# A change to a kernel

A Trainium2 kernel in raw Bass. Each change is traced through the code before it is run; then its result is given, and at the end why.

## The inputs

From the reference program:

~~~python
kernel_name = 'mk_seq_preln_d1_jaxref_r4_3d0f44'
_drawn_inputs = setup_inputs
def setup_inputs(seed: int=0):
    np.random.seed(seed)
    _w = jnp.asarray
    def _L0_attn_setup():
        import jax, jax.numpy as jnp
        import numpy as np
        HIDDEN = 1024
        NUM_HEADS = 32
        HEAD_DIM = HIDDEN // NUM_HEADS
        def _fp8_roundtrip(x):
            return x.astype(jnp.float8_e4m3fn).astype(jnp.float32)
        key = jax.random.key(seed)
        ks = jax.random.split(key, 10)
        B, S = (2, 1024)
        hidden_states = jax.random.normal(ks[0], (B, S, HIDDEN), dtype=jnp.float32)
        scale = 0.02
        def lin(kw, kb):
            w = jax.random.normal(kw, (HIDDEN, HIDDEN), dtype=jnp.float32) * scale
            b = jax.random.normal(kb, (HIDDEN,), dtype=jnp.float32) * scale
            return (w, b)
        wq, bq = lin(ks[1], ks[2])
        wk, bk = lin(ks[3], ks[4])
        wv, bv = lin(ks[5], ks[6])
        wl, bl = lin(ks[7], ks[8])
        wq, bq = (_fp8_roundtrip(wq), _fp8_roundtrip(bq))
        wk, bk = (_fp8_roundtrip(wk), _fp8_roundtrip(bk))
        wv, bv = (_fp8_roundtrip(wv), _fp8_roundtrip(bv))
        return {'hidden_states': hidden_states, 'wq': wq, 'bq': bq, 'wk': wk, 'bk': bk, 'wv': wv, 'bv': bv, 'wl': wl, 'bl': bl}
    _L0_attn_in = _L0_attn_setup()
    def _L0_ffn_setup():
        import jax, jax.numpy as jnp
        import numpy as np
        B, S, D_IN, D_OUT = (2, 512, 1024, 1024)
        E, K, R = (8, 2, 16)
        SCALING = 32.0 / 16.0
        key = jax.random.key(seed)
        ks = jax.random.split(key, 6)
        x = jax.random.normal(ks[0], (B, S, D_IN), dtype=jnp.float32)
        gate_w = jax.random.normal(ks[1], (E, D_IN), dtype=jnp.float32) * 0.02
        base_w = jax.random.normal(ks[2], (D_OUT, D_IN), dtype=jnp.float32) * 0.02
        base_b = jax.random.normal(ks[3], (D_OUT,), dtype=jnp.float32) * 0.02
        lora_A = jax.random.normal(ks[4], (E, R, D_IN), dtype=jnp.float32) * 0.02
        lora_B = jax.random.normal(ks[5], (E, D_OUT, R), dtype=jnp.float32) * 0.02
        return {'x': x, 'gate_w': gate_w, 'base_w': base_w, 'base_b': base_b, 'lora_A': lora_A, 'lora_B': lora_B}
    _L0_ffn_in = _L0_ffn_setup()
    _d = {'L0_attn_hidden_states': _L0_attn_in['hidden_states'], 'L0_attn_wq': _L0_attn_in['wq'], 'L0_attn_bq': _L0_attn_in['bq'], 'L0_attn_wk': _L0_attn_in['wk'], 'L0_attn_bk': _L0_attn_in['bk'], 'L0_attn_wv': _L0_attn_in['wv'], 'L0_attn_bv': _L0_attn_in['bv'], 'L0_attn_wl': _L0_attn_in['wl'], 'L0_attn_bl': _L0_attn_in['bl'], 'L0_ffn_gate_w': _L0_ffn_in['gate_w'], 'L0_ffn_base_w': _L0_ffn_in['base_w'], 'L0_ffn_base_b': _L0_ffn_in['base_b'], 'L0_ffn_lora_A': _L0_ffn_in['lora_A'], 'L0_ffn_lora_B': _L0_ffn_in['lora_B']}
    _x0 = _d['L0_attn_hidden_states']
    _d['L0_attn_hidden_states'] = jax.random.normal(jax.random.fold_in(jax.random.key(seed), 1), (2, 2048, 1024), dtype=_x0.dtype)
    del _x0
    return _d
def setup_inputs(seed=0):
    import zlib
    import numpy as np
    out = dict(_drawn_inputs(seed))
    spreads = {}
    factors = {'L0_attn_bq': 31.796, 'L0_attn_bk': 25.72, 'L0_attn_bv': 8.0, 'L0_ffn_base_b': 3.589}
    for name, (base, spread) in spreads.items():
        noise = np.random.default_rng([zlib.crc32(name.encode()), seed]).standard_normal(out[name].shape)
        drawn = base * np.exp(spread * noise) if base else spread * noise
        out[name] = jnp.asarray(drawn.astype(out[name].dtype))
    for name, factor in factors.items():
        out[name] = (out[name] * factor).astype(out[name].dtype)
    return out
~~~

## The kernel

This version passes the check below. Parts that the changes do not touch are left out, as marked.

~~~python
from contextlib import ExitStack
import concourse.bass as bass
from concourse import mybir
P = 128
QD = 32
NQ = P // QD
HID = 1024
HEADS = 32
HD = HID // HEADS
assert HD == QD and HEADS == QD
KC = HID // P
HALF = 512
NB = HID // HALF
EXPERTS = 8
RANK = 16
ER = EXPERTS * RANK
AG = ER + EXPERTS
LORA_SCALING = 32.0 / 16.0
LN_EPS = 1e-5
X_SCALE_EXP = 8
W_SCALE_EXP = 14
# ... lines 22 to 24 left out
AX = mybir.AxisListType
F32 = mybir.dt.float32
F16 = mybir.dt.float16
I32 = mybir.dt.int32
U32 = mybir.dt.uint32
RMAX = bass.bass_isa.ReduceOp.max
GROUPS = ("k", "q", "v", "base")
def block_kernel(nc, x, wT, agT, lora_b, biases, out):
    T = x.shape[0] // P
    with ExitStack() as ctx:
        def sb(name, shape, dt=F32):
            return ctx.enter_context(nc.sbuf_tensor(name, shape, dt))
        def ps(name, shape, dt=F32):
            return ctx.enter_context(nc.psum_tensor(name, shape, dt))
        def sem(name):
            return ctx.enter_context(nc.semaphore(name))
        w_hi = {g: sb(f"w_hi_{g}", [P, KC, HID], F16) for g in GROUPS}
        w_lo = {g: sb(f"w_lo_{g}", [P, KC, HID], F16) for g in GROUPS}
        ag_hi = sb("ag_hi", [P, KC, AG], F16)
        ag_lo = sb("ag_lo", [P, KC, AG], F16)
        lora_up = sb("lora_up", [P, HID])
        bias = {g: sb(f"bias_{g}", [P, HID]) for g in GROUPS}
        ident = sb("ident", [P, P])
        expert_no = sb("expert_no", [P, EXPERTS])
        eps = sb("eps", [P, 1])
# ... lines 50 to 56 stand in the diff
        w_exp = sb("w_exp", [P, NG], I32)
        w_scale_bits = sb("w_scale_bits", [P, NG], I32)
        w_undo_bits = sb("w_undo_bits", [P, NG], I32)
        w_scale = w_scale_bits[:, :].bitcast(F32)
        w_undo = w_undo_bits[:, :].bitcast(F32)
        lora_scale0 = sb("lora_scale0", [P, 1])
        lora_scale = sb("lora_scale", [P, 1])
        block_diag_len = QD * P
        work = sb("work", [P, block_diag_len + 9 * HID])
        at = [0]
        def carve(n):
# ... lines 68 to 85 stand in the diff
        x2_lo = sb("x2_lo", [P, KC, P], F16)
        low = sb("low", [P, ER])
        low_t = sb("low_t", [P, P])
        stats = sb("stats", [P, 2, 2, 6])
        mv = sb("mv", [P, 2, 2])
        var = sb("var", [P, 2])
        root_var = sb("root_var", [P, 2])
        rstd = sb("rstd", [P, 2])
        top = sb("top", [P, QD])
        den = sb("den", [P, QD])
        inv = sb("inv", [P, QD])
        logits = sb("logits", [P, EXPERTS])
# ... lines 98 to 105 left out
        hot1 = sb("hot1", [P, EXPERTS])
        hot2 = sb("hot2", [P, EXPERTS])
        w_full = sb("w_full", [P, EXPERTS])
        acc = [ps(f"acc{i}", [P, HALF]) for i in range(3)]
        turn_ps = ps("turn_ps", [P, HID])
        attn_ps = ps("attn_ps", [P, HID])
        low_ps = ps("low_ps", [P, HALF])
        w_loaded = [sem(f"w_loaded{k}") for k in range(KC)]
        ag_loaded = sem("ag_loaded")
# ... lines 115 to 126 stand in the diff
        ld_loaded = sem("ld_loaded")
        res_loaded = sem("res_loaded")
        y_stored = sem("y_stored")
        mv1 = sem("mv1")
        var1 = sem("var1")
        root1 = sem("root1")
        rstd1 = sem("rstd1")
        xn1_ready = sem("xn1_ready")
        xt_done = sem("xt_done")
        xhi_ready = sem("xhi_ready")
        xlo_ready = sem("xlo_ready")
        k_acc = sem("k_acc")
        q_acc = sem("q_acc")
        v_acc = sem("v_acc")
        k_biased = sem("k_biased")
        q_biased = sem("q_biased")
        v_biased = sem("v_biased")
        kt_ready = sem("kt_ready")
        qt_ready = sem("qt_ready")
        vt_ready = sem("vt_ready")
        qdiag_ready = sem("qdiag_ready")
        vdiag_ready = sem("vdiag_ready")
        scored = sem("scored")
# ... lines 150 to 155 left out
        pt_ready = sem("pt_ready")
        ctx_acc = sem("ctx_acc")
        ctx_turned = sem("ctx_turned")
        x1_ready = sem("x1_ready")
        mv2 = sem("mv2")
        var2 = sem("var2")
        root2 = sem("root2")
        rstd2 = sem("rstd2")
        xn2_ready = sem("xn2_ready")
        x1_biased = sem("x1_biased")
        x2t_done = sem("x2t_done")
        x2hi_ready = sem("x2hi_ready")
        x2lo_ready = sem("x2lo_ready")
        ag_acc = sem("ag_acc")
# ... lines 170 to 177 left out
        hots_ready = sem("hots_ready")
        full_ready = sem("full_ready")
        low_ready = sem("low_ready")
        low_turned = sem("low_turned")
        lowt_ready = sem("lowt_ready")
# ... lines 183 to 188 stand in the diff
        def pipeline(eng, step, tail):
            step(0, prev=False, nxt=True)
            with eng.Fori(1, T - 1) as t:
                step(t, prev=True, nxt=True)
            step(T - 1, prev=True, nxt=False)
# ... lines 194 to 231 stand in the diff
                                    pattern=[[-1, P]], channel_multiplier=1).then_inc(consts_set, 1)
            for e in range(EXPERTS):
                nc.gpsimd.memset(expert_no[:, e:e + 1], float(e)).then_inc(consts_set, 1)
# ... lines 235 to 276 stand in the diff
                    c = KC // 2
                    nc.scalar.copy(dst[:, h * c:(h + 1) * c, :],
# ... lines 279 to 289 stand in the diff
                nc.scalar.activation(e2[:, :], gap[:, :], ACT.Exp).then_inc(e2_ready, 1)
# ... lines 291 to 322 stand in the diff
                                        ALU.max).then_inc(scale_step, 1)
                dve.wait_ge(scale_step, 2 * j + 1)
# ... lines 325 to 367 stand in the diff
                dve.drain()
                nc.vector.bn_aggr(mv[:, i, :], stats[:, i, :, :].rearrange("p a b -> p (a b)")).then_inc(mean_ready, 1)
            def normalise(t, i, src, rstd_ready, ready):
                dve.wait_ge(rstd_ready, t + 1)
                nc.vector.tensor_scalar(xn, src, mv[:, i, 0:1], rstd[:, i:i + 1], ALU.subtract,
                                        ALU.mult).then_inc(ready, 1)
            def rows_lo(t, dst, hi, hi_ready, ready):
                c = KC // 2
                for h in range(2):
                    dve.wait_ge(hi_ready, 2 * t + h + 1)
                    nc.vector.tensor_tensor(dst[:, h * c:(h + 1) * c, :],
                                            turn_ps[:, h * HALF:(h + 1) * HALF].rearrange("p (k n) -> p k n", k=c),
                                            hi[:, h * c:(h + 1) * c, :], ALU.subtract).then_inc(ready, 1)
            def add_bias(t, n, g, j, bank, acc_done, biased):
                dve.wait_ge(acc_done, 2 * t + n + 1)
                s = slice(n * HALF, (n + 1) * HALF)
                nc.vector.scalar_tensor_tensor(out=ev[:, s], in0=acc[bank][:, :], scalar=w_undo[:, j:j + 1],
                                               in1=bias[g][:, s], op0=ALU.mult, op1=ALU.add).then_inc(biased, 1)
            ev_heads = ev.rearrange("p (h d) -> p h d", h=HEADS)
            dve.wait_ge(ld_loaded, 16)
# ... lines 388 to 393 stand in the diff
                                        ALU.mult)
                dve.drain()
                nc.vector.max(best[:, :], logits[:, :]).then_inc(best_ready, 1)
                dve.wait_ge(best_ready, p + 1)
                nc.vector.tensor_tensor(gap[:, :], best[:, 1:2], best[:, 0:1], ALU.subtract).then_inc(gap_ready, 1)
                nc.vector.max_index(best_at[:, :], best[:, :], logits[:, :]).then_inc(best_found, 1)
# ... lines 400 to 402 left out
                nc.vector.tensor_scalar(e_sum[:, :], e2[:, :], 1.0, None, ALU.add).then_inc(e_summed, 1)
# ... lines 404 to 406 left out
                nc.vector.tensor_tensor(w2[:, :], e2[:, :], w1[:, :], ALU.mult).then_inc(w2_ready, 1)
                dve.wait_ge(no_ready, p + 1)
                nc.vector.tensor_scalar(hot1[:, :], expert_no[:, :], best_no[:, 0:1], w1[:, 0:1], ALU.is_equal,
                                        ALU.mult).then_inc(hots_ready, 1)
                dve.wait_ge(w2_ready, p + 1)
                nc.vector.tensor_scalar(hot2[:, :], expert_no[:, :], best_no[:, 1:2], w2[:, 0:1], ALU.is_equal,
                                        ALU.mult).then_inc(hots_ready, 1)
                dve.wait_ge(hots_ready, 2 * p + 2)
                nc.vector.tensor_tensor(w_full[:, :], hot1[:, :], hot2[:, :], ALU.add).then_inc(full_ready, 1)
                dve.wait_ge(full_ready, p + 1)
                nc.vector.scalar_tensor_tensor(
                    out=low[:, :].rearrange("p (e r) -> p e r", e=EXPERTS),
                    in0=acc[0][:, 0:ER].rearrange("p (e r) -> p e r", e=EXPERTS), scalar=lora_scale[:, 0:1],
                    in1=w_full[:, :].unsqueeze(2).to_broadcast([P, EXPERTS, RANK]),
                    op0=ALU.mult, op1=ALU.mult).then_inc(low_ready, 1)
            def finish(p, n):
                s = slice(n * HALF, (n + 1) * HALF)
                if n == 0:
                    dve.wait_ge(x1_biased, p + 1)
# ... lines 426 to 473 stand in the diff
                nc.vector.reciprocal(inv[:, :], den[:, :]).then_inc(inv_ready, 1)
                dve.wait_ge(inv_ready, t + 1)
                nc.vector.tensor_tensor(s3, s3, inv[:, :].unsqueeze(2).to_broadcast([P, QD, QD]),
                                        ALU.mult).then_inc(prob_ready, 1)
                dve.wait_ge(prob_ready, t + 1)
                if prev:
# ... lines 480 to 601 stand in the diff
    import concourse.bacc as bacc
    from concourse.bass_utils import run_bass_kernel_spmd
    def get(name):
        return np.asarray(inputs[name])
    x = get("L0_attn_hidden_states")
    B, S, D = x.shape
    arrays = {
        "x_dram": x.reshape(B * S, D),
        "wT_dram": np.stack([get("L0_attn_wk").T, get("L0_attn_wq").T, get("L0_attn_wv").T,
                             get("L0_ffn_base_w").T]),
        "agT_dram": np.concatenate([get("L0_ffn_lora_A").reshape(ER, D).T, get("L0_ffn_gate_w").T], axis=1),
# ... lines 613 to 623 left out
~~~

## The check

Each version is built for the chip and then run in the instruction-level simulator with its race detector on. The run must end, and the outputs must be finite and agree with the reference within bounds. A version can fail by a data race, a semaphore race, a deadlock, NaN or inf, wrong values, a read of memory that it has not written, or a refusal by the build. The simulator fills memory that was never written with NaN and refuses most reads of bytes that still belong to an earlier tile. The race detector takes semaphore waits and drains, with what follows from them, as order. Queue order serves between TensorE's matmuls and transposes, except in the row-tile case below; on another engine it does not order a compute instruction's write after an earlier compute instruction's read, whatever the distance. It also counts as data races, when nothing orders them, two engines on one PSUM bank and 32-partition quadrant, reads included; two matmuls from different row tiles of one tiling mode into one bank and quadrant; and two Pool instructions in which different Q7 cores both read or both write the same 16 partitions, the cores being counted from each operand's start partition. A wait on an engine's compute instruction covers its earlier compute instructions. Most reads of SBUF or PSUM bytes last written under another tensor's name are refused, padding included.

## Change 1, to the kernel above

~~~diff
--- before.py
+++ after.py
@@ -50,7 +50,7 @@
         pow_half = sb("pow_half", [P, 1])
         x_scale = sb("x_scale", [P, 1])
         NG = len(GROUPS) + 1
-        w_chunk_max = sb("w_chunk_max", [P, NG, KC])
+        w_chunk_sum = sb("w_chunk_sum", [P, NG, KC])
         w_part_max = sb("w_part_max", [P, NG])
         w_max = sb("w_max", [P, NG])
         w_clamped = sb("w_clamped", [P, NG])
@@ -68,18 +68,26 @@
             at[0] += n
             return work[:, at[0] - n:at[0]]
         stage = work[:, 0:KC * HID].rearrange("p (k n) -> p k n", k=KC)
-        ag_stage = work[:, KC * HID:KC * HID + KC * AG].rearrange("p (k n) -> p k n", k=KC)
+        ag_stage = work[:, 0:KC * AG].rearrange("p (k n) -> p k n", k=KC)
+        AG_CHUNKS = -(-KC * AG // HID)
+        diag = carve(block_diag_len).rearrange("p (t c) -> p t c", t=QD)
+        res = carve(HID)
+        x1 = carve(HID)
+        soft = carve(HID)
+        pt = carve(HID)
+        assert at[0] == KC * HID
         ld = carve(HID)
         xn = carve(HID)
-        res = carve(HID)
-        x1 = carve(HID)
         ev = carve(HID)
         kt = carve(HID)
         turned = carve(HID)
-        soft = carve(HID)
-        pt = carve(HID)
         y = kt
-        diag = carve(block_diag_len).rearrange("p (t c) -> p t c", t=QD)
+        lo_bits = sb("lo_bits", [P, 3])
+        lo_float = sb("lo_float", [P, 1])
+        lo_flag = sb("lo_flag", [P, 1])
+        lo_flag_all = sb("lo_flag_all", [P, 1])
+        lo_flag_int = sb("lo_flag_int", [P, 1], I32)
+        turned3 = turned.rearrange("p (t c) -> p t c", t=QD)
         x_hi = sb("x_hi", [P, KC, P], F16)
         x_lo = sb("x_lo", [P, KC, P], F16)
         x2_hi = sb("x2_hi", [P, KC, P], F16)
@@ -115,12 +123,18 @@
         const_loaded = sem("const_loaded")
         ident_zero = sem("ident_zero")
         consts_set = sem("consts_set")
-        max_chunk = sem("max_chunk")
+        sum_chunk = sem("sum_chunk")
         max_part = sem("max_part")
         max_all = sem("max_all")
         scale_step = sem("scale_step")
         scale_ready = sem("scale_ready")
-        w_hi_done = sem("w_hi_done")
+        undo_ready = sem("undo_ready")
+        w_hi_act = sem("w_hi_act")
+        w_hi_dve = sem("w_hi_dve")
+        lo_step = sem("lo_step")
+        lo_flagged = sem("lo_flagged")
+        lo_reduced = sem("lo_reduced")
+        flag_ready = sem("flag_ready")
         w_lo_done = sem("w_lo_done")
         diag_zero = sem("diag_zero")
         lora_scaled = sem("lora_scaled")
@@ -183,6 +197,7 @@
         base_acc = sem("base_acc")
         base_free = sem("base_free")
         block = ctx.enter_context(nc.Block())
+        ACT_HI = 5
         n_split = NG * KC
         def rows(ap, t):
             return ap[bass.ds(t * P, P), :]
@@ -194,38 +209,47 @@
             tail(T)
         @block.sync
         def _(sp):
+            sp.dma_start(ld, rows(x, 0)).then_inc(ld_loaded, 16)
             for j in range(len(GROUPS)):
                 for k in range(KC):
                     if j:
-                        sp.wait_ge(w_hi_done, (j - 1) * KC + k + 1)
                         sp.wait_ge(w_lo_done, (j - 1) * KC + k + 1)
                     sp.dma_start(stage[:, k, :], wT[j, k * P:(k + 1) * P, :]).then_inc(w_loaded[k], 16)
                 if j == 0:
-                    sp.dma_start(ag_stage, agT.rearrange("(k p) n -> p k n", p=P)).then_inc(ag_loaded, 16)
-                    sp.dma_start(lora_up[:, :], lora_b).then_inc(const_loaded, 16)
                     for b, g in enumerate(GROUPS):
                         sp.dma_start(bias[g][:, :], biases[b:b + 1, :].to_broadcast([P, HID])).then_inc(
                             const_loaded, 16)
-            sp.wait_ge(w_hi_done, n_split)
+                    sp.dma_start(lora_up[:, :], lora_b).then_inc(const_loaded, 16)
+                    sp.wait_ge(xn1_ready, 1)
+                    sp.dma_start(ld, rows(x, 1)).then_inc(ld_loaded, 16)
+            sp.wait_ge(w_lo_done, (len(GROUPS) - 1) * KC + AG_CHUNKS)
+            sp.dma_start(ag_stage, agT.rearrange("(k p) n -> p k n", p=P)).then_inc(ag_loaded, 16)
             sp.wait_ge(w_lo_done, n_split)
-            sp.dma_start(ld, rows(x, 0)).then_inc(ld_loaded, 16)
             sp.dma_start(res, rows(x, 0)).then_inc(res_loaded, 16)
             def store(p):
                 sp.wait_ge(base_free, 2 * p + 4)
                 sp.dma_start(rows(out, p), y).then_inc(y_stored, 16)
             def step(t, prev, nxt):
-                if nxt:
+                if prev and nxt:
                     sp.wait_ge(xn1_ready, t + 1)
                     sp.dma_start(ld, rows(x, t + 1)).then_inc(ld_loaded, 16)
                 if prev:
+                    sp.wait_ge(x1_ready, t)
+                    sp.dma_start(res, rows(x, t)).then_inc(res_loaded, 16)
                     store(t - 1)
-                if nxt:
-                    sp.wait_ge(x1_ready, t + 1)
-                    sp.dma_start(res, rows(x, t + 1)).then_inc(res_loaded, 16)
             pipeline(sp, step, lambda t: store(t - 1))
             sp.wait_ge(y_stored, 16 * T)
         @block.gpsimd
         def _(pool):
+            def root(t, i, mv_ready, var_ready, root_ready, rstd_ready):
+                pool.wait_ge(mv_ready, t + 1)
+                nc.gpsimd.tensor_tensor(var[:, i:i + 1], mv[:, i, 1:2], eps[:, :], ALU.add).then_inc(var_ready, 1)
+                pool.wait_ge(var_ready, t + 1)
+                nc.gpsimd.tensor_tensor(root_var[:, i:i + 1], var[:, i:i + 1], pow_half[:, :],
+                                        ALU.pow).then_inc(root_ready, 1)
+                pool.wait_ge(root_ready, t + 1)
+                nc.gpsimd.tensor_tensor(rstd[:, i:i + 1], root_var[:, i:i + 1], x_scale[:, :],
+                                        ALU.mult).then_inc(rstd_ready, 1)
             nc.gpsimd.memset(ident[:, :], 0.0).then_inc(ident_zero, 1)
             pool.wait_ge(ident_zero, 1)
             nc.gpsimd.affine_select(out=ident[:, :], in_=ident[:, :], compare_op=ALU.not_equal, fill=1.0, base=0,
@@ -235,42 +259,61 @@
             nc.gpsimd.memset(eps[:, :], LN_EPS).then_inc(consts_set, 1)
             nc.gpsimd.memset(pow_half[:, :], -0.5).then_inc(consts_set, 1)
             nc.gpsimd.memset(x_scale[:, :], 2.0 ** X_SCALE_EXP).then_inc(consts_set, 1)
+            pool.wait_ge(consts_set, EXPERTS + 4)
+            root(0, 0, mv1, var1, root1, rstd1)
             for j in range(NG):
                 pool.wait_ge(max_part, j + 1)
                 nc.gpsimd.partition_all_reduce(w_max[:, j:j + 1], w_part_max[:, j:j + 1], P, RMAX).then_inc(max_all, 1)
-            pool.wait_ge(w_hi_done, n_split)
             pool.wait_ge(w_lo_done, n_split)
             nc.gpsimd.memset(diag, 0.0).then_inc(diag_zero, 1)
-            pool.wait_ge(consts_set, EXPERTS + 4)
-            def root(t, i, mv_ready, var_ready, root_ready, rstd_ready):
-                pool.wait_ge(mv_ready, t + 1)
-                nc.gpsimd.tensor_tensor(var[:, i:i + 1], mv[:, i, 1:2], eps[:, :], ALU.add).then_inc(var_ready, 1)
-                pool.wait_ge(var_ready, t + 1)
-                nc.gpsimd.tensor_tensor(root_var[:, i:i + 1], var[:, i:i + 1], pow_half[:, :],
-                                        ALU.pow).then_inc(root_ready, 1)
-                pool.wait_ge(root_ready, t + 1)
-                nc.gpsimd.tensor_tensor(rstd[:, i:i + 1], root_var[:, i:i + 1], x_scale[:, :],
-                                        ALU.mult).then_inc(rstd_ready, 1)
-            root(0, 0, mv1, var1, root1, rstd1)
             pool.wait_ge(const_loaded, 16 * (len(GROUPS) + 1))
+            def norm2(p):
+                root(p, 1, mv2, var2, root2, rstd2)
+            def base_bias(p):
+                pool.wait_ge(xn2_ready, p + 1)
+                nc.gpsimd.tensor_tensor(x1, x1, bias["base"][:, :], ALU.add).then_inc(x1_biased, 1)
+            def spread(ready):
+                for g in (2, 3):
+                    s = slice(g * QD, (g + 1) * QD)
+                    nc.gpsimd.tensor_copy(diag[s, :, s], turned3[s, :, :]).then_inc(ready, 1)
+                    pool.drain()
             def step(t, prev, nxt):
                 if nxt:
+                    pool.wait_ge(xn1_ready, t + 1)
                     root(t + 1, 0, mv1, var1, root1, rstd1)
-                root(t, 1, mv2, var2, root2, rstd2)
-                pool.wait_ge(xn2_ready, t + 1)
-                nc.gpsimd.tensor_tensor(x1, x1, bias["base"][:, :], ALU.add).then_inc(x1_biased, 1)
-            pipeline(pool, step, lambda t: None)
+                if prev:
+                    norm2(t - 1)
+                pool.drain()
+                pool.wait_ge(diag_zero, 1)
+                pool.wait_ge(qt_ready, t + 1)
+                if prev:
+                    pool.wait_ge(ctx_acc, t)
+                spread(qdiag_ready)
+                if prev:
+                    base_bias(t - 1)
+                else:
+                    pool.wait_ge(lo_flagged, 1)
+                    nc.gpsimd.partition_all_reduce(lo_flag_all[:, :], lo_flag[:, :], P, RMAX).then_inc(lo_reduced, 1)
+                pool.drain()
+                pool.wait_ge(diag_zero, 1)
+                pool.wait_ge(vt_ready, t + 1)
+                pool.wait_ge(scored, t + 1)
+                spread(vdiag_ready)
+            def tail(t):
+                norm2(t - 1)
+                base_bias(t - 1)
+            pipeline(pool, step, tail)
         @block.scalar
         def _(act):
-            def split_hi(dst, src, j):
-                nc.scalar.activation(dst, src, ACT.Copy, scale=w_scale[:, j:j + 1]).then_inc(w_hi_done, 1)
-            for j, g in enumerate(GROUPS):
+            def prepare(j, staged, hi, loaded, count):
+                for k in range(KC):
+                    act.wait_ge(loaded[k], count)
+                    nc.scalar.activation(hi[:, k, :], staged[:, k, :], ACT.Abs,
+                                         accum_out=w_chunk_sum[:, j, k:k + 1]).then_inc(sum_chunk, 1)
                 act.wait_ge(scale_ready, j + 1)
-                for k in range(KC):
-                    split_hi(w_hi[g][:, k, :], stage[:, k, :], j)
-            act.wait_ge(scale_ready, NG)
-            for k in range(KC):
-                split_hi(ag_hi[:, k, :], ag_stage[:, k, :], NG - 1)
+                for k in range(ACT_HI):
+                    nc.scalar.activation(hi[:, k, :], staged[:, k, :], ACT.Copy,
+                                         scale=w_scale[:, j:j + 1]).then_inc(w_hi_act, 1)
             def rows_hi(t, dst, done, ready):
                 for h in range(2):
                     act.wait_ge(done, 2 * t + h + 1)
@@ -279,11 +322,13 @@
                                    turn_ps[:, h * HALF:(h + 1) * HALF].rearrange("p (k n) -> p k n", k=c)
                                    ).then_inc(ready, 1)
             def spread(ready):
-                src = turned.rearrange("p (t c) -> p t c", t=QD)
-                for g in range(NQ):
+                for g in (0, 1):
                     s = slice(g * QD, (g + 1) * QD)
-                    nc.scalar.copy(diag[s, :, s], src[s, :, :]).then_inc(ready, 1)
+                    nc.scalar.copy(diag[s, :, s], turned3[s, :, :]).then_inc(ready, 1)
             rows_hi(0, x_hi, xt_done, xhi_ready)
+            for j, g in enumerate(GROUPS):
+                prepare(j, stage, w_hi[g], w_loaded, 16 * (j + 1))
+            prepare(NG - 1, ag_stage, ag_hi, [ag_loaded] * KC, 16)
             act.wait_ge(diag_zero, 1)
             def gate_exp(p):
                 act.wait_ge(gap_ready, p + 1)
@@ -291,32 +336,36 @@
             def low_copy(p):
                 act.wait_ge(low_turned, p + 1)
                 nc.scalar.copy(low_t[:, :], low_ps[:, 0:P]).then_inc(lowt_ready, 1)
-            def dense_side(p):
-                rows_hi(p, x2_hi, x2t_done, x2hi_ready)
-                gate_exp(p)
-                low_copy(p)
             def step(t, prev, nxt):
-                if prev:
-                    dense_side(t - 1)
                 act.wait_ge(qt_ready, t + 1)
                 if prev:
                     act.wait_ge(ctx_acc, t)
                 spread(qdiag_ready)
+                if prev:
+                    rows_hi(t - 1, x2_hi, x2t_done, x2hi_ready)
+                    gate_exp(t - 1)
                 if nxt:
                     act.wait_ge(v_acc, 2 * t + 2)
                     rows_hi(t + 1, x_hi, xt_done, xhi_ready)
+                if prev:
+                    low_copy(t - 1)
                 act.wait_ge(shifted, t + 1)
                 nc.scalar.activation(soft, soft, ACT.Exp, scale=SCORE_SCALE).then_inc(exped, 1)
                 act.wait_ge(vt_ready, t + 1)
                 act.wait_ge(scored, t + 1)
                 spread(vdiag_ready)
-            pipeline(act, step, lambda t: dense_side(t - 1))
+            def tail(t):
+                rows_hi(t - 1, x2_hi, x2t_done, x2hi_ready)
+                gate_exp(t - 1)
+                low_copy(t - 1)
+            pipeline(act, step, tail)
         @block.vector
         def _(dve):
             nc.vector.memset(low[:, :], 0.0).then_inc(base_free, 2)
-            def scales(j):
-                dve.wait_ge(max_chunk, sum(chunks[:j + 1]))
-                nc.vector.tensor_reduce(w_part_max[:, j:j + 1], w_chunk_max[:, j, 0:chunks[j]], AX.X,
+            nc.vector.memset(logits[:, :], 0.0).then_inc(y_stored, 16)
+            def prepare(j, staged, hi, lo):
+                dve.wait_ge(sum_chunk, KC * (j + 1))
+                nc.vector.tensor_reduce(w_part_max[:, j:j + 1], w_chunk_sum[:, j, :], AX.X,
                                         ALU.max).then_inc(max_part, 1)
                 dve.wait_ge(max_all, j + 1)
                 nc.vector.tensor_scalar(w_clamped[:, j:j + 1], w_max[:, j:j + 1], 2.0 ** -90, None,
@@ -325,43 +374,47 @@
                 nc.vector.tensor_single_scalar(w_exp[:, j:j + 1], w_clamped[:, j:j + 1].bitcast(I32), 0x7F800000,
                                                ALU.bitwise_and).then_inc(scale_step, 1)
                 dve.wait_ge(scale_step, 2 * j + 2)
+                nc.vector.tensor_scalar(w_scale_bits[:, j:j + 1], w_exp[:, j:j + 1], -1.0,
+                                        float((W_SCALE_EXP + 254) << 23), ALU.mult, ALU.add).then_inc(scale_ready, 1)
                 nc.vector.tensor_scalar(w_undo_bits[:, j:j + 1], w_exp[:, j:j + 1],
                                         float((W_SCALE_EXP + X_SCALE_EXP) << 23), None, ALU.subtract
                                         ).then_inc(undo_ready, 1)
-                nc.vector.tensor_scalar(w_scale_bits[:, j:j + 1], w_exp[:, j:j + 1], -1.0,
-                                        float((W_SCALE_EXP + 254) << 23), ALU.mult, ALU.add).then_inc(scale_ready, 1)
-            undo_ready = sem("undo_ready")
-            chunks = [KC] * len(GROUPS) + [1]
-            def split_lo(dst, src, hi, j):
-                nc.vector.scalar_tensor_tensor(out=dst, in0=src, scalar=w_scale[:, j:j + 1], in1=hi,
-                                               op0=ALU.mult, op1=ALU.subtract).then_inc(w_lo_done, 1)
-            for j, g in enumerate(GROUPS):
+                dve.wait_ge(scale_ready, j + 1)
+                for k in range(ACT_HI, KC):
+                    nc.vector.tensor_scalar(hi[:, k, :], staged[:, k, :], w_scale[:, j:j + 1], None,
+                                            ALU.mult).then_inc(w_hi_dve, 1)
                 for k in range(KC):
-                    dve.wait_ge(w_loaded[k], 16 * (j + 1))
-                    nc.vector.tensor_reduce(w_chunk_max[:, j, k:k + 1], stage[:, k, :], AX.X, ALU.max,
-                                            apply_absolute_value=True).then_inc(max_chunk, 1)
-                scales(j)
-                if j == len(GROUPS) - 1:
-                    dve.wait_ge(ag_loaded, 16)
-                    nc.vector.tensor_reduce(w_chunk_max[:, NG - 1, 0:1], ag_stage, AX.XY, ALU.max,
-                                            apply_absolute_value=True).then_inc(max_chunk, 1)
-                    scales(NG - 1)
-                for k in range(KC):
-                    dve.wait_ge(w_hi_done, j * KC + k + 1)
-                    dve.wait_ge(scale_ready, j + 1)
-                    split_lo(w_lo[g][:, k, :], stage[:, k, :], w_hi[g][:, k, :], j)
-            for k in range(KC):
-                dve.wait_ge(w_hi_done, len(GROUPS) * KC + k + 1)
-                split_lo(ag_lo[:, k, :], ag_stage[:, k, :], ag_hi[:, k, :], NG - 1)
-            dve.wait_ge(undo_ready, NG)
-            nc.vector.tensor_tensor(lora_scale0[:, :], w_undo[:, NG - 1:NG], w_scale[:, NG - 2:NG - 1],
-                                    ALU.mult).then_inc(lora_scaled, 1)
-            dve.wait_ge(lora_scaled, 1)
-            nc.vector.tensor_scalar(lora_scale[:, :], lora_scale0[:, :], 2.0 ** X_SCALE_EXP * LORA_SCALING, None,
-                                    ALU.mult).then_inc(lora_scaled, 1)
-            dve.wait_ge(lora_scaled, 2)
-            dve.wait_ge(const_loaded, 16 * (len(GROUPS) + 1))
-            dve.wait_ge(consts_set, EXPERTS + 4)
+                    if k < ACT_HI:
+                        dve.wait_ge(w_hi_act, j * ACT_HI + k + 1)
+                    else:
+                        dve.wait_ge(w_hi_dve, j * (KC - ACT_HI) + k - ACT_HI + 1)
+                    nc.vector.scalar_tensor_tensor(out=lo[:, k, :], in0=staged[:, k, :],
+                                                   scalar=w_scale[:, j:j + 1], in1=hi[:, k, :], op0=ALU.mult,
+                                                   op1=ALU.subtract).then_inc(w_lo_done, 1)
+            def prepare_group(g):
+                j = GROUPS.index(g)
+                prepare(j, stage, w_hi[g], w_lo[g])
+            def prepare_experts():
+                prepare(NG - 1, ag_stage, ag_hi, ag_lo)
+                dve.wait_ge(undo_ready, NG)
+                nc.vector.tensor_tensor(lora_scale0[:, :], w_undo[:, NG - 1:NG], w_scale[:, NG - 2:NG - 1],
+                                        ALU.mult).then_inc(lora_scaled, 1)
+                dve.wait_ge(lora_scaled, 1)
+                nc.vector.tensor_scalar(lora_scale[:, :], lora_scale0[:, :], 2.0 ** X_SCALE_EXP * LORA_SCALING,
+                                        None, ALU.mult).then_inc(lora_scaled, 1)
+                dve.wait_ge(lora_scaled, 2)
+            def flag_low_parts():
+                for j, g in enumerate(("k", "q", "v")):
+                    nc.vector.tensor_reduce(lo_bits[:, j:j + 1],
+                                            w_lo[g][:, :, :].rearrange("p k n -> p (k n)").bitcast(I32), AX.X,
+                                            ALU.max, apply_absolute_value=True).then_inc(lo_step, 1)
+                dve.wait_ge(lo_step, 3)
+                nc.vector.tensor_reduce(lo_float[:, :], lo_bits[:, :], AX.X, ALU.max).then_inc(lo_step, 1)
+                dve.wait_ge(lo_step, 4)
+                nc.vector.tensor_scalar(lo_flag[:, :], lo_float[:, :], 0.0, None, ALU.not_equal).then_inc(lo_flagged, 1)
+            def publish_flag():
+                dve.wait_ge(lo_reduced, 1)
+                nc.vector.tensor_copy(lo_flag_int[:, :], lo_flag_all[:, :]).then_inc(flag_ready, 1)
             def ln_stats(i, src, mean_ready):
                 for h in range(2):
                     nc.vector.bn_stats(stats[:, i, h, :], src[:, h * HALF:(h + 1) * HALF])
@@ -388,6 +441,10 @@
             ln_stats(0, ld, mv1)
             normalise(0, 0, ld, rstd1, xn1_ready)
             rows_lo(0, x_lo, x_hi, xhi_ready, xlo_ready)
+            prepare_group("k")
+            prepare_group("q")
+            dve.wait_ge(const_loaded, 16 * (len(GROUPS) + 1))
+            dve.wait_ge(consts_set, EXPERTS + 4)
             def gating(p):
                 dve.wait_ge(ag_acc, p + 1)
                 nc.vector.tensor_scalar(logits[:, :], acc[0][:, ER:AG], w_undo[:, NG - 1:NG], None,
@@ -426,48 +483,76 @@
                 dve.wait_ge(base_acc, 2 * p + n + 1)
                 nc.vector.scalar_tensor_tensor(out=y[:, s], in0=acc[1 + n][:, :], scalar=w_undo[:, NG - 2:NG - 1],
                                                in1=x1[:, s], op0=ALU.mult, op1=ALU.add).then_inc(base_free, 1)
+            def attention_end(p):
+                dve.wait_ge(ctx_acc, p + 1)
+                nc.vector.transpose(ev_heads, attn_ps[:, :].rearrange("p (t h) -> p h t", t=QD)
+                                    ).then_inc(ctx_turned, 1)
+                dve.wait_ge(ctx_turned, p + 1)
+                dve.wait_ge(res_loaded, 16 * (p + 1))
+                dve.wait_ge(base_free, 2 * p + 2)
+                nc.vector.tensor_tensor(x1, ev, res, ALU.add).then_inc(x1_ready, 1)
+                dve.wait_ge(x1_ready, p + 1)
+            def norm2(p):
+                dve.wait_ge(xt_done, 2 * p + 2)
+                normalise(p, 1, x1, rstd2, xn2_ready)
             def step(t, prev, nxt):
                 add_bias(t, 0, "k", 0, 0, k_acc, k_biased)
-                add_bias(t, 1, "k", 0, 1, k_acc, k_biased)
                 if nxt:
                     dve.wait_ge(ld_loaded, 16 * (t + 2))
                     ln_stats(0, ld, mv1)
+                add_bias(t, 1, "k", 0, 1, k_acc, k_biased)
                 dve.wait_ge(k_biased, 2 * t + 2)
+                if prev:
+                    dve.wait_ge(y_stored, 16 * t)
                 nc.vector.transpose(kt.rearrange("p (t h) -> p h t", t=QD), ev_heads).then_inc(kt_ready, 1)
+                dve.wait_ge(kt_ready, t + 1)
+                if prev:
+                    attention_end(t - 1)
+                else:
+                    prepare_group("v")
+                add_bias(t, 0, "q", 1, 2, q_acc, q_biased)
+                if prev:
+                    ln_stats(1, x1, mv2)
+                add_bias(t, 1, "q", 1, 0, q_acc, q_biased)
+                dve.wait_ge(q_biased, 2 * t + 2)
+                if prev:
+                    dve.wait_ge(vdiag_ready, NQ * t)
+                nc.vector.transpose(turned.rearrange("p (t h) -> p h t", t=QD), ev_heads).then_inc(qt_ready, 1)
+                if prev:
+                    norm2(t - 1)
+                else:
+                    prepare_group("base")
+                    prepare_experts()
+                dve.wait_ge(qt_ready, t + 1)
+                add_bias(t, 0, "v", 2, 1, v_acc, v_biased)
                 if prev:
                     rows_lo(t - 1, x2_lo, x2_hi, x2hi_ready, x2lo_ready)
                 if nxt:
                     if prev:
                         dve.wait_ge(x2t_done, 2 * t)
                     normalise(t + 1, 0, ld, rstd1, xn1_ready)
-                dve.wait_ge(kt_ready, t + 1)
-                add_bias(t, 0, "q", 1, 2, q_acc, q_biased)
-                if prev:
-                    gating(t - 1)
-                add_bias(t, 1, "q", 1, 1, q_acc, q_biased)
-                dve.wait_ge(q_biased, 2 * t + 2)
-                if prev:
-                    dve.wait_ge(vdiag_ready, NQ * t)
-                nc.vector.transpose(turned.rearrange("p (t h) -> p h t", t=QD), ev_heads).then_inc(qt_ready, 1)
-                dve.wait_ge(qt_ready, t + 1)
-                add_bias(t, 0, "v", 2, 2, v_acc, v_biased)
-                add_bias(t, 1, "v", 2, 0, v_acc, v_biased)
+                add_bias(t, 1, "v", 2, 2, v_acc, v_biased)
                 dve.wait_ge(v_biased, 2 * t + 2)
                 dve.wait_ge(qdiag_ready, NQ * (t + 1))
                 nc.vector.transpose(turned.rearrange("p (t d) -> p d t", t=QD),
                                     ev.rearrange("p (h d) -> p d h", h=HEADS)).then_inc(vt_ready, 1)
+                dve.wait_ge(vt_ready, t + 1)
+                if prev:
+                    gating(t - 1)
                 if nxt:
                     dve.wait_ge(v_acc, 2 * t + 2)
                     rows_lo(t + 1, x_lo, x_hi, xhi_ready, xlo_ready)
+                if not prev:
+                    flag_low_parts()
                 dve.wait_ge(scored, t + 1)
                 scores = attn_ps[:, :].rearrange("p (t c) -> p t c", t=QD)
                 s3 = soft.rearrange("p (t c) -> p t c", t=QD)
                 nc.vector.tensor_reduce(top[:, :], scores, AX.X, ALU.max).then_inc(top_ready, 1)
                 dve.wait_ge(top_ready, t + 1)
-                if prev:
-                    dve.wait_ge(pt_ready, t)
                 nc.vector.tensor_tensor(s3, scores, top[:, :].unsqueeze(2).to_broadcast([P, QD, QD]),
                                         ALU.subtract).then_inc(shifted, 1)
+                if prev:
+                    finish(t - 1, 0)
                 dve.wait_ge(exped, t + 1)
                 nc.vector.tensor_reduce(den[:, :], s3, AX.X, ALU.add).then_inc(den_ready, 1)
                 dve.wait_ge(den_ready, t + 1)
@@ -480,122 +565,151 @@
                     dve.wait_ge(ctx_acc, t)
                 nc.vector.transpose(pt, soft).then_inc(pt_ready, 1)
                 if prev:
-                    finish(t - 1, 0)
                     finish(t - 1, 1)
-                dve.wait_ge(vt_ready, t + 1)
-                dve.wait_ge(ctx_acc, t + 1)
-                nc.vector.transpose(ev_heads, attn_ps[:, :].rearrange("p (t h) -> p h t", t=QD)
-                                    ).then_inc(ctx_turned, 1)
-                dve.wait_ge(ctx_turned, t + 1)
-                dve.wait_ge(res_loaded, 16 * (t + 1))
-                if prev:
-                    dve.wait_ge(base_free, 2 * t + 2)
-                nc.vector.tensor_tensor(x1, ev, res, ALU.add).then_inc(x1_ready, 1)
-                dve.wait_ge(x1_ready, t + 1)
+                else:
+                    publish_flag()
+                dve.wait_ge(pt_ready, t + 1)
+            def tail(t):
+                attention_end(t - 1)
                 ln_stats(1, x1, mv2)
-                if nxt:
-                    dve.wait_ge(xt_done, 2 * t + 4)
-                normalise(t, 1, x1, rstd2, xn2_ready)
-                if prev:
-                    dve.wait_ge(y_stored, 16 * t)
-            def tail(t):
+                norm2(t - 1)
                 rows_lo(t - 1, x2_lo, x2_hi, x2hi_ready, x2lo_ready)
                 gating(t - 1)
+                dve.wait_ge(y_stored, 16 * t)
                 finish(t - 1, 0)
                 finish(t - 1, 1)
             pipeline(dve, step, tail)
         @block.tensor
         def _(pe):
             pe.wait_ge(consts_set, EXPERTS + 4)
-            pe.wait_ge(w_hi_done, n_split)
-            pe.wait_ge(w_lo_done, n_split)
-            pe.wait_ge(const_loaded, 16 * (len(GROUPS) + 1))
             def turn_rows(t, xn_ready, done):
                 pe.wait_ge(xn_ready, t + 1)
                 for k in range(KC):
                     mm = nc.tensor.transpose(turn_ps[:, k * P:(k + 1) * P], xn[:, k * P:(k + 1) * P], ident[:, :])
                     if k % (KC // 2) == KC // 2 - 1:
                         mm.then_inc(done, 1)
-            def product(dst, hi, lo, w_h, w_l, cols, more=False):
+            def attend_one(moving, i):
+                return nc.tensor.matmul(attn_ps[:, i * QD:(i + 1) * QD], diag[:, i, :],
+                                        moving[:, i * QD:(i + 1) * QD], start=True, stop=True)
+            def project(t, g, n, bank, done, any_low, moving=None, first=0, attended=None):
+                cols = slice(n * HALF, (n + 1) * HALF)
+                dst = acc[bank][:, :]
                 for k in range(KC):
-                    nc.tensor.matmul(dst, hi[:, k, :], w_h[:, k, cols], start=(k == 0), stop=False)
-                    nc.tensor.matmul(dst, hi[:, k, :], w_l[:, k, cols], start=False, stop=False)
-                    mm = nc.tensor.matmul(dst, lo[:, k, :], w_h[:, k, cols], start=False,
-                                          stop=(k == KC - 1 and not more))
-                return mm
-            def project(g, n, bank, done):
-                product(acc[bank][:, :], x_hi, x_lo, w_hi[g], w_lo[g],
-                        slice(n * HALF, (n + 1) * HALF)).then_inc(done, 1)
+                    nc.tensor.matmul(dst, x_hi[:, k, :], w_hi[g][:, k, cols], start=(k == 0), stop=False)
+                    if moving is not None:
+                        attend_one(moving, first + k)
+                if any_low is None:
+                    for k in range(KC):
+                        nc.tensor.matmul(dst, x_hi[:, k, :], w_lo[g][:, k, cols], start=False, stop=False)
+                else:
+                    with pe.If(any_low > 0):
+                        for k in range(KC):
+                            nc.tensor.matmul(dst, x_hi[:, k, :], w_lo[g][:, k, cols], start=False, stop=False)
+                for k in range(KC):
+                    mm = nc.tensor.matmul(dst, x_lo[:, k, :], w_hi[g][:, k, cols], start=False, stop=(k == KC - 1))
+                    if k == KC - 1:
+                        mm.then_inc(done, 1)
+                    if moving is not None:
+                        small = attend_one(moving, first + KC + k)
+                if attended is not None:
+                    small.then_inc(attended, 1)
             def experts(p):
                 pe.wait_ge(x2hi_ready, 2 * p + 2)
                 pe.wait_ge(x2lo_ready, 2 * p + 2)
-                product(acc[0][:, 0:AG], x2_hi, x2_lo, ag_hi, ag_lo, slice(0, AG)).then_inc(ag_acc, 1)
+                dst = acc[0][:, 0:AG]
+                for k in range(KC):
+                    nc.tensor.matmul(dst, x2_hi[:, k, :], ag_hi[:, k, :], start=(k == 0), stop=False)
+                    nc.tensor.matmul(dst, x2_hi[:, k, :], ag_lo[:, k, :], start=False, stop=False)
+                    mm = nc.tensor.matmul(dst, x2_lo[:, k, :], ag_hi[:, k, :], start=False, stop=(k == KC - 1))
+                mm.then_inc(ag_acc, 1)
             def turn_low(p):
                 pe.wait_ge(low_ready, p + 1)
                 nc.tensor.transpose(low_ps[:, 0:P], low[:, :], ident[:, :]).then_inc(low_turned, 1)
-            def dense(p, n):
-                s = slice(n * HALF, (n + 1) * HALF)
-                product(acc[1 + n][:, :], x2_hi, x2_lo, w_hi["base"], w_lo["base"], s, more=True)
+            def dense(n, moving=None, tokens=range(0)):
+                cols = slice(n * HALF, (n + 1) * HALF)
+                dst = acc[1 + n][:, :]
+                parts = ((x2_hi, w_hi["base"]), (x2_hi, w_lo["base"]), (x2_lo, w_hi["base"]))
+                for m in range(3 * KC):
+                    rows_part, w_part = parts[m % 3]
+                    nc.tensor.matmul(dst, rows_part[:, m // 3, :], w_part[:, m // 3, cols], start=(m == 0),
+                                     stop=False)
+                    if m < len(tokens):
+                        small = attend_one(moving, tokens[m])
+                        if tokens[m] == QD - 1:
+                            small.then_inc(scored, 1)
+            def dense_lora(p):
                 pe.wait_ge(lowt_ready, p + 1)
-                nc.tensor.matmul(acc[1 + n][:, :], low_t[:, :], lora_up[:, s], start=False,
-                                 stop=True).then_inc(base_acc, 1)
-            def attend(moving):
-                m = moving.rearrange("p (t c) -> p t c", t=QD)
-                for i in range(QD):
-                    mm = nc.tensor.matmul(attn_ps[:, i * QD:(i + 1) * QD], diag[:, i, :], m[:, i, :],
-                                          start=True, stop=True)
-                return mm
+                for n in range(NB):
+                    nc.tensor.matmul(acc[1 + n][:, :], low_t[:, :], lora_up[:, n * HALF:(n + 1) * HALF],
+                                     start=False, stop=True).then_inc(base_acc, 1)
+            def context_ready(p):
+                pe.wait_ge(vdiag_ready, NQ * (p + 1))
+                pe.wait_ge(pt_ready, p + 1)
             turn_rows(0, xn1_ready, xt_done)
+            any_low = [None]
             def step(t, prev, nxt):
                 pe.wait_ge(xhi_ready, 2 * t + 2)
                 pe.wait_ge(xlo_ready, 2 * t + 2)
-                if prev:
-                    pe.wait_ge(v_biased, 2 * t)
-                project("k", 0, 0, k_acc)
+                if not prev:
+                    pe.wait_ge(w_lo_done, KC)
+                else:
+                    pe.wait_ge(q_biased, 2 * t)
+                project(t, "k", 0, 0, k_acc, any_low[0])
                 if prev:
                     pe.wait_ge(base_free, 2 * t - 1)
-                project("k", 1, 1, k_acc)
+                    context_ready(t - 1)
+                project(t, "k", 1, 1, k_acc, any_low[0], moving=pt if prev else None)
+                if prev:
+                    pe.wait_ge(base_free, 2 * t)
+                else:
+                    pe.wait_ge(w_lo_done, 2 * KC)
+                project(t, "q", 0, 2, q_acc, any_low[0], moving=pt if prev else None, first=2 * KC,
+                        attended=ctx_acc if prev else None)
+                pe.wait_ge(k_biased, 2 * t + 2)
+                project(t, "q", 1, 0, q_acc, any_low[0])
+                if not prev:
+                    pe.wait_ge(w_lo_done, 3 * KC)
+                project(t, "v", 0, 1, v_acc, any_low[0])
                 if prev:
                     turn_rows(t - 1, xn2_ready, x2t_done)
-                if prev:
-                    pe.wait_ge(base_free, 2 * t)
-                project("q", 0, 2, q_acc)
-                pe.wait_ge(k_biased, 2 * t + 2)
-                if prev:
+                pe.wait_ge(q_biased, 2 * t + 1)
+                project(t, "v", 1, 2, v_acc, any_low[0])
+                if prev:
+                    pe.wait_ge(q_biased, 2 * t + 2)
                     experts(t - 1)
-                project("q", 1, 1, q_acc)
-                pe.wait_ge(q_biased, 2 * t + 1)
-                project("v", 0, 2, v_acc)
-                if prev:
-                    turn_low(t - 1)
                 if nxt:
                     if prev:
                         pe.wait_ge(x2lo_ready, 2 * t)
                     turn_rows(t + 1, xn1_ready, xt_done)
-                if prev:
-                    pe.wait_ge(low_ready, t)
-                project("v", 1, 0, v_acc)
                 pe.wait_ge(kt_ready, t + 1)
                 pe.wait_ge(qdiag_ready, NQ * (t + 1))
                 if prev:
                     pe.wait_ge(ctx_turned, t)
-                attend(kt).then_inc(scored, 1)
-                if prev:
-                    pe.wait_ge(q_biased, 2 * t + 2)
-                    dense(t - 1, 0)
                     pe.wait_ge(v_biased, 2 * t + 1)
-                    dense(t - 1, 1)
-                pe.wait_ge(vdiag_ready, NQ * (t + 1))
-                pe.wait_ge(pt_ready, t + 1)
-                attend(pt).then_inc(ctx_acc, 1)
+                    dense(0, kt, range(3 * KC))
+                    turn_low(t - 1)
+                    pe.wait_ge(v_biased, 2 * t + 2)
+                    dense(1, kt, range(3 * KC, QD))
+                    dense_lora(t - 1)
+                else:
+                    for i in range(QD):
+                        small = attend_one(kt, i)
+                    small.then_inc(scored, 1)
+                    pe.wait_ge(flag_ready, 1)
+                    any_low[0] = pe.value_load(lo_flag_int[0:1, 0:1], min_val=0, max_val=1)
             def tail(t):
+                context_ready(t - 1)
+                for i in range(QD):
+                    small = attend_one(pt, i)
+                small.then_inc(ctx_acc, 1)
                 turn_rows(t - 1, xn2_ready, x2t_done)
-                pe.wait_ge(v_biased, 2 * t)
+                pe.wait_ge(low_ready, t - 1)
                 experts(t - 1)
+                pe.wait_ge(base_free, 2 * t)
+                dense(0)
                 turn_low(t - 1)
-                pe.wait_ge(base_free, 2 * t)
-                dense(t - 1, 0)
-                dense(t - 1, 1)
+                dense(1)
+                dense_lora(t - 1)
             pipeline(pe, step, tail)
 def kernel(**inputs):
     import numpy as np
~~~

### Trace

1. Hunks in order.
 - `w_chunk_sum` replaces the max buffer.
 - `work` is recarved: diag, res, x1, soft and pt lie under `stage`; ld, xn, ev, kt and turned lie above it. `ag_stage` moves to offset 0. The `lo_*` flag buffers are new.
 - Semaphores `sum_chunk`, `w_hi_act`, `w_hi_dve`, `lo_*` and `flag_ready` are added, and `undo_ready` moves up from the vector block; `ACT_HI = 5`.
 - SP: `ld` loads first, `ag_stage` last, and `res` one step later.
 - Pool: `root` goes early; the engine takes spread groups 2 and 3 and the flag reduction.
 - ACT: Abs with `accum_out`, five hi chunks per group, and a new step order.
 - DVE: preparation is woven into step 0, and attention end and norm2 move to the next step. A memset adds 16 to `y_stored`.
 - PE: banks are reassigned, context matmuls are interleaved, and low products sit under `pe.If`.

2. Layout. diag is 0..4096, and res, x1, soft and pt reach 8192 = KC*HID, as the assert says. Five more carves end at 13312 = 4096 + 9*1024. ag_stage covers 1088 columns, so AG_CHUNKS = 2, and SP waits for `w_lo_done` 24+2 = 26. That means base chunks 0 and 1 are finished. `res` and the diag memset wait for 40. soft and pt are written only after DVE passes `qdiag_ready` 4, which needs diag_zero and so 40. New buffers take tens of bytes and PSUM is unchanged.

3. Does the sum-based scale damage values? A row sum of |w| is at least the max, so fp16 hi cannot overflow. For 1024 entries of 0.02 spread the sum is near 16, so scaled weights are about 20 and lo is about 2^-7. An fp16 lo with a subnormal step of 2^-24 keeps ample bits. fp8 weights of groups k, q and v fit in hi exactly, so lo is zero and skipping it changes nothing. A nonzero pattern raises the flag, since the int32 view is reduced by absolute value before `not_equal`. A stray negative zero only makes the flag conservative.

4. Preparation races. Abs writes all eight hi chunks. DVE waits for `sum_chunk` 8(j+1) before the scale, so both ACT's Copy and DVE's chunks 5..7 come later. For lo, j=1, k=4 waits for w_hi_act 10, and k=7 waits for w_hi_dve 6; the totals match. SP reuses chunk k after `w_lo_done`, which follows hi and Abs. Is w_undo read by add_bias unwaited? It is issued before the DVE hi chunks, and the waits on `w_hi_dve` cover it. `flag_low_parts` reads w_lo after the wait on vt_ready, which covers the v splits.

5. Step 0 for a cycle. SP loads ld, then k, the biases and lora_up, then waits for xn1_ready 1. DVE's ln_stats gives mv1; Pool has consts_set 12 (1+8+3) and returns rstd1. PE turns, ACT runs rows_hi, and DVE runs rows_lo before prepare k. Pool's all-reduce loop serves j=0..4. DVE prepares v after kt, and base and experts after qt; PE's q needs w_lo_done 16 and v needs 24, both met earlier. Pool's root(1) needs mv1 2, already given. DVE's qdiag wait is served by ACT and Pool once 40 is reached. Pool then waits for lo_flagged, which DVE gives after rows_lo(1), needing ACT's rows_hi(1) and PE's turn_rows(1); neither needs the flag. No cycle shows.

6. Banks, t=5. k0 on bank 0: q_biased 10, and step 4's turn_low waited for low_ready 4, covering the gating read. k1 on bank 1: base_free 9, which is 2+2*3+1 = finish(3,0). q0 on bank 2: base_free 10. q1 on bank 0 waits for k_biased 12, which also covers v0 on bank 1. v1 on bank 2 waits for q_biased 11. Experts on bank 0 wait for q_biased 12; dense takes banks 1 and 2 after v_biased 11 and 12. At t=1, base_free is already 2, but xlo_ready 4 comes after DVE's v additions of step 0, so banks 1 and 2 are free. In the tail `low_ready` T-1 and `base_free` 2T hold.

7. attn_ps. Context tokens run 0..15 in k1 and 16..31 in q0; the last carries ctx_acc. pt_ready covers DVE's reads of the scores. New scores wait for `ctx_turned`. Scores run 0..23 in dense(0) and 24..31 in dense(1), and token 31 increments scored. Each small product is complete alone, so clearing written-bits of its bank harms no accumulation.

8. xn: norm2(4) at t=5 waits for xt_done 10, while tile 5's turn gives 12. Is that a write over live input? rows_lo(5) in step 4 waited for xhi_ready 12, and ACT had waited for xt_done 12, which closes it. normalise(6) waits for x2t_done 10. turn_ps reuse waits for x2lo_ready 10, then xhi/xlo 14 in the next step.

9. ev, x1, turned. attention_end overwrites ev after kt_ready; q additions follow x1_ready. x1 waits for base_free 2p+2, after finish read it and after Pool's x1_biased. turned waits for vdiag_ready 4t and then qdiag_ready 4(t+1), two increments each from ACT and Pool. Diag writers wait for ctx_acc or scored. soft is protected by the pt_ready wait closing each step.

10. Pool cores. A copy starting at partition 64 or 96 is counted from core 0, so it conflicts with full-width operations. `pool.drain()` stands after norm2, after each copy and after base_bias or the reduction. The diag memset is waited on by diag_zero. Operands are SBUF, which GpSimd may use.

11. kt and y. y_stored starts at 16, so step t's wait for 16t means store(t-2) exactly; at t=1 it is the memset. y is written after scored, so PE has finished with kt. ACT in step t waits in turn for gap, xt_done, low_turned and shifted; PE and DVE reach each without needing a later ACT step.

12. SP ends with `sp.wait_ge(y_stored, 16 * T)`. The total is now 16(T+1), and DVE's tail already waited for 16T, so the last store is not waited for. Nothing writes y or out afterwards, and 16T is reached by one fixed set of increments. The source is intact and the DMA will still land if the run drains its queues. Whether block exit objects is not printed; the Trainium skill does not say.

13. Register use. PE waits for `flag_ready` before value_load of an I32 scalar, and the value is used in later steps only. Start and stop sit outside the If, so accumulation is well formed either way.

14. Weighing. No unordered access or wrong count that bites was found. The riskiest new access is xn overwritten by norm2, closed by rows_lo's wait on xhi_ready. The residual doubts are the short final store wait and the builder's treatment of the If. The forecast is a pass.

Verdict before the run: it passes the check (chance of passing: 72 in 100).

### Result

The version failed with a semaphore race.

~~~text
SemaphoreRace: The program ends on core 0 but no engine of the core is ordered after these semaphore increments. Wait for each on core 0 before the program ends (a plain Pool drain also waits for Pool's own DMAs):
  semaphore $129 y_stored: SP (I-164) (incremented it to 528)
~~~

## Trying a fix

Step 12 found this. The vector engine's `memset` seeds `y_stored` with 16, so T = 32 stores end at 528, while `sp.wait_ge(y_stored, 16 * T)` accepts 512 and leaves the last store unordered. The SP wait must count the seed; the other waits already do.

~~~diff
--- before.py
+++ after.py
@@ -239,5 +239,5 @@
                     store(t - 1)
             pipeline(sp, step, lambda t: store(t - 1))
-            sp.wait_ge(y_stored, 16 * T)
+            sp.wait_ge(y_stored, 16 * (T + 1))
         @block.gpsimd
         def _(pool):
~~~

The seed and 32 stores add exactly 528, so the new wait can be met and orders every store before the end. No wait in the kernel's own code needs SP after it, so no cycle arises. The vector waits for 16 * t still stand for the seed and the stores through t-2. The remaining risk is a wrong value or another fault that this end-of-program message hid; the matching load counts make that fairly unlikely. Chance of passing: 88 in 100.

The patched version passed the check.

The pass confirms that the final wait was short by one store; the patched version was not run on a chip. The patch cures the fault: SP now waits until the last store has landed, and every store had been meant to be covered. It gives up no overlap between tiles and no part of the change, and the printed vector waits on the same semaphore need no mending.

## Why change 1 failed

The deciding rule comes from the message: each DMA increment must be ordered before some engine before the program ends. Before the change nothing seeded the semaphore, so the same final threshold was the sum of all the stores.

On a chip, the last 128 output rows could still be in flight when the instruction streams end. No printed line settles whether the program's end drains DMA queues, so harm there is unclear.

The trace in hindsight. Step 12 found the place and then dismissed it. It noted that "the last store is not waited for", then assumed that "the DMA will still land if the run drains its queues". That draining was never established, and step 14 reduced it to a residual doubt.

The Trainium skill's DMA page makes the full count of the completion semaphore the evidence that data has landed. The final `wait_ge` exists to cover the last store, so a total above its threshold was a reason to forecast a failure.

Step 11 correctly traced the offset inside the loop: DVE's wait for 16t means `store(t-2)`. The same sum applied to SP's last line gives the fault.

To carry over. When a change adds a priming increment to a DMA completion semaphore, recount every wait on it, the final one included. A last store that no engine is ordered after before the program ends is a failure in this check. A wait for its full count gives that order, and for Pool's own DMAs a plain Pool drain does too.
